# Batched two-attention transformer block with stencil update and conditioned normalisation

A Trainium2 kernel in raw Bass, and a series of changes to it. Each change is traced through the code, then its result is given.

The kernel runs 32 batches as up to six interleaved Python generators, each passing a 256 by 256 activation through normalisation, biased attention, a stencil update, causal attention and feed-forward layers. An `Engine` object wraps each queue: every compute call increments that engine's current semaphore, a DMA increments its slot's by 16, and the returned token (semaphore, count, estimated time) is what later instructions wait for. SBUF tiles and PSUM banks circulate through `Ring` lists, where `put` stores the tokens of a buffer's last users and the next user waits for them. Attention is split into eight stages from `stack` to `product`, which `in_turn` lets each head group enter in numbered order. Estimated times only choose which generator issues next; ordering on the chip rests on the semaphore counts.

## The inputs

The reference program's inputs, by name, type and shape:

~~~text
x: float32 [32, 256, 256]
condB_t: float32 [32]
itok_B_34_63: int32 [32]
fside_Bx16xSxS_0: float32 [32, 16, 256, 256]
condB_dt: float32 [32]
condB_gatescore: float32 [32]
mask_Bx1xSxS_bk0: bool [32, 1, 256, 256]
L0_cond_W1: float32 [128, 512]
L0_cond_b1: float32 [512]
L0_cond_W2: float32 [512, 512]
L0_cond_b2: float32 [512]
L0_cond_Wsc: float32 [512, 256]
L0_cond_bsc: float32 [256]
L0_cond_Wsh: float32 [512, 256]
L0_cond_bsh: float32 [256]
L0_cond_gamma: float32 [256, 256]
L0_cond_beta: float32 [256, 256]
L0_cond_W_in: float32 [256, 256]
L0_cond_b_in: float32 [256]
L0_cond_W_out: float32 [256, 256]
L0_cond_b_out: float32 [256]
L1_cond_W_ada: float32 [256, 512]
L1_cond_b_ada: float32 [512]
L1_cond_Wq: float32 [256, 256]
L1_cond_bq: float32 [256]
L1_cond_Wk: float32 [256, 256]
L1_cond_bk: float32 [256]
L1_cond_Wv: float32 [256, 256]
L1_cond_bv: float32 [256]
L1_cond_Wo: float32 [256, 256]
L1_cond_bo: float32 [256]
L1_cond_W1: float32 [256, 1024]
L1_cond_b1: float32 [1024]
L1_cond_W2: float32 [1024, 256]
L1_cond_b2: float32 [256]
L1_cond_g2: float32 [256]
L1_cond_beta2: float32 [256]
L2_cond_A_grid: float32 [2, 256, 256]
L2_cond_B_grid: float32 [3, 256, 256]
L3_cond_Wq: float32 [256, 256]
L3_cond_bq: float32 [256]
L3_cond_Wk: float32 [256, 256]
L3_cond_bk: float32 [256]
L3_cond_Wv: float32 [256, 256]
L3_cond_bv: float32 [256]
L3_cond_Wo: float32 [256, 256]
L3_cond_bo: float32 [256]
L3_cond_W1: float32 [256, 1024]
L3_cond_b1: float32 [1024]
L3_cond_W2: float32 [1024, 256]
L3_cond_b2: float32 [256]
L3_cond_gamma1: float32 [256]
L3_cond_beta1: float32 [256]
L3_cond_gamma2: float32 [256]
L3_cond_beta2: float32 [256]
~~~

## The kernel

This version passes the check below. Parts that the changes do not touch are left out, as marked.

~~~python
import math
from contextlib import ExitStack
import numpy as np
import concourse.bass as bass
from concourse import mybir
F32 = mybir.dt.float32
F32R = mybir.dt.float32r
BF16 = mybir.dt.bfloat16
FP16 = mybir.dt.float16
U8 = mybir.dt.uint8
I32 = mybir.dt.int32
ALU = mybir.AluOpType
ACT = mybir.ActivationFunctionType
AX = mybir.AxisListType
NEG = -1.0e30
EPS = 1e-5
COLS = {}
_n = 0
for _name, _k in (("b_in", 2), ("bq1", 2), ("bk1", 2), ("bf1", 8), ("bq3", 2), ("bk3", 2), ("bf3", 8),
                  ("g2", 2), ("beta2", 2), ("ga1", 2), ("be1", 2), ("ga2", 2), ("be2", 2),
                  ("c1", 4), ("c2", 4), ("csc", 2), ("csh", 2), ("ada", 4),
                  ("fr0", 1), ("ph0", 1), ("pi0", 1), ("fr1", 1)):
    COLS[_name] = (_n, _n + _k)
    _n += _k
NCOL = _n
ROWS = {n: i for i, n in enumerate(("b_out", "bv1", "bo1", "b21", "bv3", "bo3", "b23"))}
SQUARE = {n: 8192 + 512 * i for i, n in enumerate(("W_in", "W_out", "o1", "o3", "q1", "k1", "v1", "q3", "k3", "v3"))}
class Engine:
    def __init__(self, eng, new_sem, name, cost, delay):
        self.eng, self.new_sem, self.name, self.cost, self.delay = eng, new_sem, name, cost, delay
        self.table = None
        self.seen = {}
        self.sem, self.count, self.n_sems = None, 0, 0
        self.at = 0.0
    def wait(self, tokens):
        for sem, value, _ in tokens:
            if self.seen.get(sem.name, 0) < value:
                self.seen[sem.name] = value
                self.eng.wait_ge(sem, value)
    def when(self, tokens, cost):
        self.at = max([self.at, *(x[2] for x in tokens)]) + cost
        return self.at
    def __call__(self, tokens, fn, cost=None, table=None):
        self.wait(tokens)
        cost = self.cost if cost is None else cost
        if table not in (None, self.table):
            self.table, cost = table, cost + 1.28
        if self.sem is None or self.count >= 4000:
            self.sem, self.count = self.new_sem(f"s_{self.name}{self.n_sems}"), 0
            self.n_sems += 1
        self.count += 1
        fn(self.eng).then_inc(self.sem, 1)
        return (self.sem, self.count, self.when(tokens, cost) + self.delay)
    def go(self, tokens, fn, cost=None, table=None):
        yield max([0.0, *(x[2] for x in tokens)]), self
        return self(tokens, fn, cost, table)
    def send(self, tokens, slot, out, in_, more=False, lag=2.3):
        yield max([0.0, *(x[2] for x in tokens)]), self
        return self.dma(tokens, slot, out, in_, more, lag)
    def dma(self, tokens, slot, out, in_, more=False, lag=2.3):
        self.wait(tokens if more else [*tokens, (slot[0], slot[1], 0.0)])
        slot[1] += 16
        self.eng.dma_start(out, in_).then_inc(slot[0], 16)
        return (slot[0], slot[1], self.when(tokens, self.cost) + lag)
class Buf:
    def __init__(self, t):
        self.t, self.free = t, []
class Ring:
    def __init__(self, tensors):
        self.bufs = [Buf(t) for t in tensors]
    def get(self):
        while not self.bufs:
            yield None
        return self.bufs.pop(0)
    def put(self, buf, tokens):
        buf.free = list(tokens)
        self.bufs.append(buf)
class Shared(Ring):
    def __init__(self, tensors, most):
        super().__init__(tensors)
        self.most, self.oldest, self.held, self.owner = most, 0, {}, {}
    def get(self, b):
        while not self.bufs or b != self.oldest and len(self.bufs) - 1 < self.most - self.held.get(self.oldest, 0):
            yield None
        buf = self.bufs.pop(0)
        self.held[b] = self.held.get(b, 0) + 1
        assert self.held[b] <= self.most
        self.owner[id(buf)] = b
        return buf
    def put(self, buf, tokens):
        self.held[self.owner[id(buf)]] -= 1
        super().put(buf, tokens)
def build(nc, A, OUT, scr, NB=32, NS=6):
    ctx = ExitStack()
    with ctx:
        def sb(name, shape, dt=F32):
            return ctx.enter_context(nc.sbuf_tensor(name, shape, dt))
        def sem(name):
            return ctx.enter_context(nc.semaphore(name))
        def slot(name):
            return [sem(name), 0]
        PE, DV, AC, PL, SP = (Engine(e, sem, n, c, s) for e, n, c, s in (
            (nc.tensor, "pe", 1.31, 0.2), (nc.vector, "dve", 0.6, 0.15), (nc.scalar, "act", 0.52, 0.17),
            (nc.gpsimd, "pool", 1.23, 0.12), (nc.sync, "sp", 0.65, 0.0)))
        Wf = sb("Wf", [128, 4 * 2048 + len(SQUARE) * 512])
        ident = sb("ident", [128, 128])
        ones = sb("ones", [128, 128])
        gT, bT = sb("gT", [128, 512]), sb("bT", [128, 512])
        cA0, cB0, cP, cM, cB, cH = (sb(n, [128, 512]) for n in ("cA0", "cB0", "cP", "cM", "cB", "cH"))
        er, eg = sb("er", [128, 16]), sb("eg", [128, 16])
        Gm = sb("Gm", [128, 1024])
        rows = sb("rows", [128, len(ROWS) * 256])
        cols = sb("cols", [128, NCOL])
        caus = sb("caus", [128, 256])
        mh = sb("mh", [128, 2])
        hs, hb = sb("hs", [128, 2, 32]), sb("hb", [128, 2, 32])
        dtb, gtb = sb("dtb", [128, 32]), sb("gtb", [128, 32])
        MU = [sb(f"MU{i}", [128, 512], U8) for i in range(2)]
        MN = sb("MN", [128, 512], BF16)
        BT = [sb(f"BT{i}", [128, 1024]) for i in range(3)]
        Qs = [sb(f"Qs{i}", [128, 512], F32R) for i in range(2)]
        Ks = [sb(f"Ks{i}", [128, 1024], F32R) for i in range(2)]
        U = Shared([sb(f"U{i}", [128, 512]) for i in range(34)], 8)
        SM = Ring([sb(f"SM{i}", [128, 16]) for i in range(8)])
        PB = Ring([sb(f"PB{i}", [128, 512]) for i in range(4)])
        PH = Ring([sb(f"PH{i}", [128, 512], FP16) for i in range(4)])
        PO = Ring([sb(f"PO{i}", [128, 512], FP16) for i in range(4)])
        VP = Ring([sb(f"VP{i}", [128, 2 * 16 * 52], BF16) for i in range(3)])
        mx = [sb(f"mx{i}", [128, 64]) for i in range(2)]
        RD = Ring([sb(f"RD{i}", [128, 128]) for i in range(2)])
        bank = [ctx.enter_context(nc.psum_tensor(f"bank{i}", [128, 512], F32)) for i in range(8)]
        LB, SB_, TB, VB = Ring(bank[0:3]), Ring(bank[3:5]), Ring(bank[5:7]), Ring(bank[7:8])
# ... lines 133 to 141 left out
        d_out = [slot(f"d_out{i}") for i in range(2)]
        def col(name, i=0):
            a = COLS[name][0] + i
            return cols[:, a:a + 1]
        def row(name):
            return rows[:, ROWS[name] * 256:ROWS[name] * 256 + 256]
        def row2(name):
            return row(name).unsqueeze(1).broadcast_to([128, 2, 256])
        def v2(t):
            return t[:, :].rearrange("p (a n) -> p a n", a=2)
        def f32(t):
            return t[:, :].bitcast(F32)
        def wide(v):
            return v.unsqueeze(1).broadcast_to([128, 2, 256])
# ... lines 156 to 159 left out
        t_caus = PL([t_c0], lambda e: e.affine_select(out=caus[:, 128:256], in_=caus[:, 128:256],
                                                      compare_op=ALU.is_ge, fill=NEG, base=0,
                                                      pattern=[[-1, 128]], channel_multiplier=1))
        t_ones = DV([], lambda e: e.memset(ones[:, :], 1.0 / 128))
        t_mh = DV([], lambda e: e.memset(mh[:, :], -0.5))
        t_kz = []
        for i in range(len(Qs)):
            t_kz.append(DV([], lambda e, i=i: e.memset(f32(Ks[i]), 0.0)))
            t_kz.append(DV([], lambda e, i=i: e.memset(f32(Qs[i]), 0.0)))
        for vp in VP.bufs:
            vp.free = [DV([], lambda e, t=vp.t: e.memset(t[:, :], 1.0))]
        for n, (o, a) in enumerate(((cols[:, :], A["cols"]), (dtb[:, :], A["dt"].unsqueeze(0).broadcast_to([128, 32])),
                     (gtb[:, :], A["gate"].unsqueeze(0).broadcast_to([128, 32])))):
            t_cols = SP.dma([], d_cst[0], o, a, n > 0)
        a, z = COLS["bf1"]
        t_cols = DV([t_cols], lambda e: e.tensor_scalar(cols[:, a:z], cols[:, a:z], 0.5, None, ALU.mult))
        for n in ("bq1", "bq3"):
            a, z = COLS[n]
            t_cols = DV([t_cols], lambda e: e.tensor_scalar(cols[:, a:z], cols[:, a:z], 0.25, None, ALU.mult))
        def run(g):
            try:
                while True:
                    next(g)
            except StopIteration as e:
                return e.value
        def embed(xc, t_in, freq, phase, phase2, out, n):
# ... lines 186 to 188 left out
            c3 = 2 * math.pi - c1 - c2
            t = DV([t_in, t_cols] + sm[0].free, lambda e: e.tensor_scalar(e0, xc, freq, None, ALU.mult))
            t = DV([t] + sm[2].free, lambda e: e.tensor_scalar(y, e0, 1 / (2 * math.pi), phase, ALU.mult, ALU.add))
            t = DV([t] + sm[1].free, lambda e: e.tensor_scalar(k, y, 12582912.0, 12582912.0, ALU.add, ALU.subtract))
            for c in (c1, c2, c3):
                t = DV([t], lambda e, c=c: e.scalar_tensor_tensor(out=e0, in0=k, scalar=-c, in1=e0,
# ... lines 195 to 201 left out
        def half_silu(z, t_z, out):
            h = run(U.get(0))
            n = z.shape[-1]
            t = AC([t_z] + h.free, lambda e: e.activation(h.t[:, 0:n], z, ACT.Tanh))
            t = DV([t], lambda e: e.scalar_tensor_tensor(out=out, in0=h.t[:, 0:n], scalar=1.0, in1=z,
                                                         op0=ALU.add, op1=ALU.mult))
            U.put(h, [t])
            return t
# ... lines 210 to 242 left out
        t_e1 = embed(tv[:, 7, :], t, col("fr1"), 0.25, math.pi / 2, em[:, 2, :], 32)
        def small_lin(waits, n_out, n_k, weight, rhs, evac):
            b = run(LB.get())
            for m in range(n_out):
                def mm(e, m=m):
                    for k in range(n_k):
                        last = e.matmul(b.t[:, m * 32:m * 32 + 32], weight(k, m), rhs(k),
                                        start=(k == 0), stop=(k == n_k - 1))
                    return last
                t = PE(waits + b.free, mm)
            t = evac(b.t, t)
            LB.put(b, [t])
            return t
        def evac_half(name, n, dst, plus):
            def go(ps, t):
                for m in range(n):
                    t2 = DV([t, t_cols], lambda e, m=m: e.tensor_scalar(dst[:, m, :], ps[:, m * 32:m * 32 + 32],
                                                                        col(name, m), plus, ALU.add, ALU.mult))
                return t2
            return go
# ... lines 263 to 279 left out
        b_ = run(LB.get())
        def mm(e):
            for k in range(2):
                last = e.matmul(b_.t[0:32, :], hc[:, 8 + k, :], CWA[k].t[:, :],
                                start=(k == 0), stop=(k == 1))
            return last
# ... lines 286 to 296 left out
        def load_x():
            for b in range(NB):
                while b > state["started"] + 1:
                    yield None
                xt = yield from U.get(b)
                t = yield from SP.send(xt.free, d_x[b % 2], xt.t[:, :], A["xT"][b])
                t_x[b] = (xt, t)
        def edges(t, base):
            v = t[:, :].rearrange("p (a n) -> p a n", a=2)
            return [v[:, :, 252 * i:252 * i + 4] for i in range(2)]
        def e4(t, i):
            return t.rearrange("p (a i j) -> p a i j", a=2, i=2)[:, :, i, :]
        def several(b, n):
            got = []
            for _ in range(n):
                got.append((yield from U.get(b)))
            return got
        late = {}
        def load_rest():
# ... lines 316 to 338 left out
            for x in s:
                U.put(x, [t_cf])
            late["w3"] = yield from SP.send([], d_w[0], Wf[:, 4096:8192], A["wf"][:, 4096:8192])
            late["stencil"] = t_G, t_cf
        def lin_T(name, X, waits):
            b = yield from LB.get()
            a = SQUARE[name]
            def mm(e):
                for m in range(2):
                    for k in range(2):
                        w = Wf[:, a + k * 256 + m * 128:a + k * 256 + m * 128 + 128]
                        last = e.matmul(b.t[:, m * 256:m * 256 + 256], w, X.t[:, k * 256:k * 256 + 256],
                                        start=(k == 0), stop=(k == 1))
                return last
            return b, (yield from PE.go(waits + [t_wf] + b.free, mm, 1.8))
        def lin_N(name, X, waits):
            b = yield from LB.get()
            a = SQUARE[name]
            def mm(e):
                for m in range(2):
                    for k in range(2):
                        x = X.t[:, k * 256 + m * 128:k * 256 + m * 128 + 128]
                        last = e.matmul(b.t[:, m * 256:m * 256 + 256], x, Wf[:, a + k * 256:a + k * 256 + 256],
                                        start=(k == 0), stop=(k == 1))
                return last
            return b, (yield from PE.go(waits + [t_wf] + b.free, mm, 1.8))
        def split(u, t_u, h):
            hi, lo = (x.t[:, :].bitcast(F32R) for x in (h, u))
            t = yield from AC.go([t_u] + h.free, lambda e: e.activation(hi, u.t[:, :], ACT.Copy))
            return (yield from PL.go([t], lambda e: e.tensor_tensor(lo, u.t[:, :], h.t[:, :], ALU.subtract)))
        def turn(x, t_x):
            b = yield from LB.get()
            def mm(e):
                for d in range(2):
                    for s in range(2):
                        last = e.transpose(b.t[:, d * 256 + s * 128:d * 256 + s * 128 + 128],
                                           x[:, s * 256 + d * 128:s * 256 + d * 128 + 128], ident[:, :])
                return last
            return b, (yield from PE.go([t_x, t_id] + b.free, mm, 0.48))
        def rstd(v, out, t_v):
            t = yield from PL.go([t_v], lambda e: e.tensor_scalar(out, v, EPS, 1.0, ALU.add, ALU.mult), 0.15)
            return (yield from PL.go([t, t_mh], lambda e: e.tensor_tensor(out, out, mh[:, 0:out.shape[-1]], ALU.pow), 0.57))
        def norm_tokens(x, t_x, out, w_out):
            m = yield from SM.get()
            st, mv, rs = m.t[:, 0:12], m.t[:, 12:16], None
            for s in range(2):
                t = yield from DV.go([t_x] + m.free, lambda e, s=s: e.bn_stats(st[:, s * 6:s * 6 + 6], x[:, s * 256:s * 256 + 256]), 0.35)
            for s in range(2):
                t2 = yield from DV.go([t], lambda e, s=s: e.bn_aggr(mv[:, s * 2:s * 2 + 2], st[:, s * 6:s * 6 + 6]), 0.1)
            t = yield from rstd(mv[:, 1:4:2], st[:, 0:2], t2)
            for s in range(2):
                t3 = yield from DV.go([t] + w_out, lambda e, s=s: e.tensor_scalar(
                    out[:, s * 256:s * 256 + 256], x[:, s * 256:s * 256 + 256], mv[:, 2 * s:2 * s + 1],
                    st[:, s:s + 1], ALU.subtract, ALU.mult), 0.32)
            SM.put(m, [t3])
            return t3
        def norm_all(x, t_x, b, release):
            u = yield from U.get(b)
            h = yield from U.get(b)
            m = yield from SM.get()
            st, mv, g, v, rs = m.t[:, 0:6], m.t[:, 6:8], m.t[:, 8:10], m.t[:, 10:11], m.t[:, 11:12]
            t = yield from DV.go([t_x] + m.free, lambda e: e.bn_stats(st, x[:, :]))
            t = yield from DV.go([t], lambda e: e.bn_aggr(mv, st), 0.1)
            t = yield from DV.go([t], lambda e: e.scalar_tensor_tensor(out=mv[:, 1:2], in0=mv[:, 0:1], scalar=mv[:, 0:1],
                                                         in1=mv[:, 1:2], op0=ALU.mult, op1=ALU.add), 0.1)
            k = yield from LB.get()
            t = yield from PE.go([t, t_ones] + k.free, lambda e: e.matmul(k.t[:, 0:2], ones[:, :], mv, start=True, stop=True), 0.15)
            t = yield from DV.go([t], lambda e: e.tensor_copy(g, k.t[:, 0:2]), 0.15)
            LB.put(k, [t])
            t = yield from DV.go([t], lambda e: e.scalar_tensor_tensor(out=v, in0=g[:, 0:1], scalar=g[:, 0:1], in1=g[:, 1:2],
                                                         op0=ALU.mult, op1=ALU.subtract), 0.1)
            t = yield from DV.go([t], lambda e: e.tensor_scalar(v, v, -1.0, None, ALU.mult), 0.1)
            t_rs = yield from rstd(v, rs, t)
            t = yield from DV.go([t, t_gb] + u.free, lambda e: e.scalar_tensor_tensor(
                out=u.t[:, :], in0=x[:, :], scalar=g[:, 0:1], in1=gT[:, :], op0=ALU.subtract, op1=ALU.mult))
            release(t)
            t = yield from DV.go([t, t_rs], lambda e: e.scalar_tensor_tensor(
                out=u.t[:, :], in0=u.t[:, :], scalar=rs, in1=bT[:, :], op0=ALU.mult, op1=ALU.add))
            SM.put(m, [t])
            for d in range(2):
                t2 = yield from DV.go([t, t_hs, t_hb], lambda e, d=d: e.tensor_scalar(
                    u.t[:, d * 256:d * 256 + 256], u.t[:, d * 256:d * 256 + 256], hs[:, d, b:b + 1],
                    hb[:, d, b:b + 1], ALU.mult, ALU.add), 0.32)
            t = yield from AC.go([t2] + h.free, lambda e: e.activation(h.t[:, :], u.t[:, :], ACT.Tanh), None, "exp")
            t = yield from DV.go([t], lambda e: e.scalar_tensor_tensor(out=u.t[:, :], in0=h.t[:, :], scalar=1.0, in1=u.t[:, :],
                                                         op0=ALU.add, op1=ALU.mult))
            U.put(h, [t])
            return u, t
        live, done = [], set()
        def add(rank, generator):
            live.append([rank, None, generator])
        n_st, n_bt, loaded = len(Qs), len(BT), {}
        state = {"n": 0, "stage": [0] * 8, "bt": {}, "mx": [[], []], "mu": [[], []], "stacked": 0,
                 "st": [list(t_kz) for _ in Qs], "btfree": [[] for _ in BT], "turn": 0, "started": -1}
        def load_biases():
            for n in range(8 * NB):
                i = n % n_bt
                if n % 8 == 0:
                    m = n // 8 % 2
                    while state["mu"][m] is None:
                        yield None
                    loaded["mask"] = yield from SP.send(state["mu"][m], d_m[m], MU[m][:, :], A["mask"][n // 8])
                    state["mu"][m] = None
                while state["btfree"][i] is None:
                    yield None
                w, state["btfree"][i] = state["btfree"][i], None
                loaded[n] = (yield from SP.send(w, d_bt[i], BT[i][:, :], A["bias"][n // 8, n % 8],
                                                 lag=5.0)), loaded["mask"]
        def mask_biases():
            last = []
            for n in range(8 * NB):
                while n not in loaded:
                    yield None
                m = n // 8 % 2
                bt = v2(BT[n % n_bt])
                t_b, t_m = loaded.pop(n)
                if n % 8 == 0:
                    t_mn = yield from PL.go([t_m, *last], lambda e: e.tensor_scalar(MN[:, :], MU[m][:, :], NEG, None, ALU.mult),
                                            1.9)
                    state["mu"][m] = [t_mn]
                t = yield from PL.go([t_b, t_mn], lambda e: e.tensor_tensor(
                    bt, bt, MN[:, :].unsqueeze(1).broadcast_to([128, 2, 512]), ALU.add), 2.1)
                state["bt"][n], last = t, [t]
        def heads(x, b, ctx_, V, Qt, Kt, waits):
            causal = x == 3
            if not causal:
                state["turn"] = b + 1
            number = state["n"]
            state["n"] += 1
            mxt, mx_i = mx[number % 2], number % 2
            t_q, t_k, t_v = waits
            stacks = {}
            pairs = [(j, et) for j in range(4) for et in range(2)]
# ... lines 472 to 494 left out
            def until(ready):
                while not ready():
                    yield None
            def score(n):
                j, et = pairs[n]
                yield from until(lambda: j in stacks)
                t_st, i = stacks[j]
                k2 = Ks[i][0:96, et * 512:et * 512 + 512].rearrange("p (h k) -> p h k", h=2)
                for q in range(2):
                    sbk = yield from SB_.get()
                    w = 128 if causal and q == 0 else 256
                    def mm(e):
                        o = sbk.t[:, 0:2 * w].rearrange("p (h k) -> p h k", h=2)
                        return e.matmul(o, Qs[i][0:96, et * 256 + q * 128:et * 256 + q * 128 + 128], k2[:, :, 0:w],
                                        start=True, stop=True)
                    t = yield from PE.go([t_st] + sbk.free, mm, 0.22)
                    banks.append((sbk, t, w))
                if et == 1:
                    state["st"][i] = [t]
            def bias(n):
                if not causal:
                    nb = 8 * b + n
                    yield from until(lambda: nb in state["bt"])
                    bt, t_b = BT[nb % n_bt], state["bt"].pop(nb)
                for q in range(2):
                    yield from until(lambda: banks)
                    pb = yield from PB.get()
                    sbk, t, w = banks.pop(0)
                    tms = []
                    for h in range(2):
                        c = 4 * n + 2 * q + h
                        if causal:
                            add_, tb = (caus[:, 128:256] if q == 0 else caus[:, :]), t_caus
                        else:
                            add_, tb = bt[:, h * 512 + q * 256:h * 512 + q * 256 + 256], t_b
                        o = pb.t[:, h * 256:h * 256 + w]
                        tms.append((yield from DV.go(
                            [t, tb] + pb.free + state["mx"][mx_i],
                            lambda e: e.tensor_tensor_reduce(o, sbk.t[:, h * w:h * w + w], add_, -1.0, 3.0e38,
                                                             ALU.add, ALU.min, mxt[:, c:c + 1]),
                            0.335 if w == 256 else 0.2)))
                    SB_.put(sbk, tms[1:])
                    sums.append((pb, tms, w))
                if not causal:
                    state["btfree"][nb % n_bt] = tms[1:]
            def exponent(n):
                for q in range(2):
                    yield from until(lambda: sums)
                    pb, tms, w = sums.pop(0)
                    te = []
                    for h in range(2):
                        c, o = 4 * n + 2 * q + h, pb.t[:, h * 256:h * 256 + w]
                        te.append((yield from AC.go([tms[h]], lambda e: e.activation(
                            o, o, ACT.Exp, scale=-1.0, bias=mxt[:, c:c + 1]), 0.4 if w == 256 else 0.29, "exp")))
                    probs.setdefault(n, []).append((pb, te))
                if n == 7:
                    state["mx"][mx_i] = te[1:]
            def flip(n):
                yield from until(lambda: len(probs.get(n, ())) == 2)
                P = probs.pop(n)
                for h in range(2):
                    tb = yield from TB.get()
                    def mm(e):
                        for c, (k, q) in enumerate(blocks):
                            last = e.transpose(tb.t[:, c * 128:c * 128 + 128],
                                               P[q][0].t[:, h * 256 + k * 128:h * 256 + k * 128 + 128], ident[:, :])
                        return last
                    t = yield from PE.go([P[0][1][h], P[1][1][h], t_id] + tb.free, mm, 0.12 * len(blocks))
                    turned.append((tb, t))
                for pb, _ in P:
                    PB.put(pb, [t])
            def high(n):
                for h in range(2):
                    yield from until(lambda: turned)
                    ph = yield from PH.get()
                    tb, t = turned.pop(0)
                    th = yield from AC.go([t] + ph.free, lambda e: e.activation(ph.t[:, 0:w_all], tb.t[:, 0:w_all],
                                                                                ACT.Copy), 0.36 if causal else 0.46)
                    highs.append((tb, ph, th))
            def low(n):
                for h in range(2):
                    yield from until(lambda: highs)
                    po = yield from PO.get()
                    tb, ph, th = highs.pop(0)
                    tl = yield from DV.go([th] + po.free, lambda e: e.tensor_tensor(
                        po.t[:, 0:w_all], tb.t[:, 0:w_all], ph.t[:, 0:w_all], ALU.subtract), 0.47 if causal else 0.6)
                    TB.put(tb, [tl])
                    pieces.setdefault(n, []).append((ph, po, th, tl))
            def product(n):
                j, et = pairs[n]
                yield from until(lambda: len(pieces.get(n, ())) == 2)
                if et == 0:
                    pv["b"] = yield from VB.get()
                vb = pv["b"]
                for h, (ph, po, th, tl) in enumerate(pieces.pop(n)):
                    head = 8 * et + 2 * j + h
                    def mm(e):
                        for q in range(2):
                            ks = [(c, k) for c, (k, qq) in enumerate(blocks) if qq == q]
                            o = (q * 4 + et * 2 + h) * 64
                            for i, (c, k) in enumerate(ks):
                                vv = V.t[:, (k * 16 + head) * 52:(k * 16 + head) * 52 + 49]
                                e.matmul(vb.t[:, o:o + 49], ph.t[:, c * 128:c * 128 + 128], vv,
                                         start=(i == 0), stop=False)
                                last = e.matmul(vb.t[:, o:o + 49], po.t[:, c * 128:c * 128 + 128], vv,
                                                start=False, stop=(i == len(ks) - 1))
                        return last
                    t = yield from PE.go([th, tl, t_v] + vb.free, mm, 0.025 * 2 * len(blocks))
                    PH.put(ph, [t])
                    PO.put(po, [t])
                if et == 1:
                    m = yield from SM.get()
                    u = yield from RD.get()
                    pvv = vb.t[:, :].rearrange("p (g c) -> p g c", c=64)
                    t1 = yield from DV.go([t] + m.free, lambda e: e.reciprocal(m.t[:, 0:8].unsqueeze(2), pvv[:, :, 48:49]), 0.12)
                    red = u.t[:, 0:128].rearrange("p (g d) -> p g d", d=16)
                    t2 = yield from DV.go([t] + u.free, lambda e: e.tensor_reduce(
                        red, pvv[:, :, 0:48].rearrange("p g (k d) -> p g d k", k=3), AX.X, ALU.add), 0.47)
                    VB.put(vb, [t1, t2])
                    o = ctx_.t[:, :].rearrange("p (a c) -> p a c", a=4)[:, :, 32 * j:32 * j + 32]\
                        .rearrange("p a (h d) -> p a h d", h=2)
                    t3 = yield from DV.go([t1, t2] + ctx_.free, lambda e: e.tensor_tensor(
                        o, u.t[:, 0:128].rearrange("p (a h d) -> p a h d", a=4, h=2),
                        m.t[:, 0:8].rearrange("p (a h) -> p a h", a=4).unsqueeze(3).broadcast_to([128, 4, 2, 16]),
# ... lines 619 to 621 left out
                    pv["t"] = t3
            stages = (score, bias, exponent, flip, high, low, product)
            def in_turn(k):
                while state["stage"][k] != number:
                    yield None
                if k == 0:
                    yield from stack()
                else:
                    assert state["stage"][3] >= number - 1
                    for n in range(len(pairs)):
                        yield from stages[k - 1](n)
                state["stage"][k] += 1
            for k in range(8):
                add(0 if k == 0 else 1 - 0.01 * k + 0.001 * b, in_turn(k))
            while state["stage"][7] <= number:
                yield None
            VP.put(V, [pv["t"]])
            return ctx_, pv["t"]
        def qkv(x, b, h, t_h):
            while x == 1 and state["turn"] != b:
# ... lines 642 to 644 left out
            V = yield from VP.get()
            res, toks = [], []
            for i, (name, sc) in enumerate((("q", 0.25), ("k", 1.0))):
                u, hi = us[i], us[2 + i]
                k, t = yield from lin_T(f"{name}{x}", h, [t_h])
                for m in range(2):
                    t2 = yield from AC.go([t, t_cols] + u.free, lambda e: e.activation(
                        u.t[:, m * 256:m * 256 + 256], k.t[:, m * 256:m * 256 + 256], ACT.Identity,
                        scale=sc, bias=col(f"b{name}{x}", m)), 0.36)
                LB.put(k, [t2])
                t3 = yield from split(u, t2, hi)
                res.append((hi, u))
                toks.append(t3)
            k, t = yield from lin_N(f"v{x}", h, [t_h])
            u = h
            t2 = yield from DV.go([t, t_rows], lambda e: e.tensor_tensor(v2(u.t), v2(k.t), row2(f"bv{x}"), ALU.add))
            LB.put(k, [t2])
            for s in range(2):
                vs = V.t[:, s * 832:s * 832 + 832].rearrange("p (h c) -> p h c", c=52)
                us = u.t[:, s * 256:s * 256 + 256].rearrange("p (h d) -> p h d", d=16)
                ta = yield from AC.go([t2] + V.free, lambda e, vs=vs, us=us: e.activation(vs[:, :, 0:16], us, ACT.Copy), 0.31)
                tb = yield from PL.go([ta], lambda e, vs=vs, us=us: e.tensor_tensor(us, us, vs[:, :, 0:16], ALU.subtract), 0.63)
                tc = yield from AC.go([tb], lambda e, vs=vs, us=us: e.activation(vs[:, :, 16:32], us, ACT.Copy), 0.31)
                td = yield from PL.go([tc], lambda e, vs=vs, us=us: e.tensor_tensor(vs[:, :, 32:48], us, vs[:, :, 16:32],
                                                                      ALU.subtract), 0.63)
            U.put(u, [td])
            return ctx_, V, res[0], res[1], (toks[0], toks[1], td)
        def proj_out(b, name, c, t_c, res, t_res):
            h = yield from U.get(b)
            k, t = yield from turn(c.t, t_c)
            U.put(c, [t])
            t = yield from AC.go([t] + h.free, lambda e: e.activation(h.t[:, :], k.t[:, :], ACT.Copy))
            LB.put(k, [t])
            k, t = yield from lin_N(name, h, [t])
            U.put(h, [t])
            t = yield from DV.go([t, t_res], lambda e: e.tensor_tensor(res.t[:, :], k.t[:, :], res.t[:, :], ALU.add))
            LB.put(k, [t])
            return t
        def ffn(x, b, h, t_h, w1, w2, bias):
            while f"w{x}" not in late:
                yield None
# ... lines 686 to 688 left out
            for g in range(4):
                k, a = (yield from LB.get()), act[g]
                def mm(e):
                    for f in range(2):
                        for d in range(2):
                            c = w1 * 2048 + d * 1024 + (2 * g + f) * 128
                            last = e.matmul(k.t[:, f * 256:f * 256 + 256], Wf[:, c:c + 128],
                                            h.t[:, d * 256:d * 256 + 256], start=(d == 0), stop=(d == 1))
                    return last
# ... lines 698 to 721 left out
            for g in range(4):
                a = act[g]
                def mm(e):
                    for f in range(2):
                        for q in range(2):
                            c = w2 * 2048 + (2 * g + f) * 256
                            last = e.matmul(acc.t[:, q * 256:q * 256 + 256],
                                            a.t[:, f * 256 + q * 128:f * 256 + q * 128 + 128], Wf[:, c:c + 256],
                                            start=(g == 0 and f == 0 and q == 0), stop=(g == 3 and f == 1),
                                            skip_group_check=True)
                    return last
                t = yield from PE.go([ts[g], t_wf] + acc.free, mm, 1.8)
                U.put(a, [t])
            return acc, t
        def scaled_turn(b, x, t_x, gn, bn):
            h = yield from U.get(b)
            k, t = yield from turn(x.t, t_x)
            U.put(x, [t])
            for d in range(2):
                t2 = yield from AC.go([t, t_cols] + h.free, lambda e, d=d: e.activation(
                    h.t[:, d * 256:d * 256 + 256], k.t[:, d * 256:d * 256 + 256], ACT.Identity,
                    scale=col(gn, d), bias=col(bn, d)), 0.45)
            LB.put(k, [t2])
            return h, t2
        def stream(b):
# ... lines 747 to 794 left out
            def inner(x, a, z):
                return v2(x)[:, :, a:z]
# ... lines 797 to 803 left out
            def edge(coef, out, t_out):
                ts = []
                for q in range(2):
                    ev = e4(s.t[:, 0:16], q)
                    ta = yield from DV.go([t_f, t_cf] + s.free, lambda e, q=q, ev=ev: e.tensor_tensor(ev, edges(f.t, 0)[q],
                                                                                  e4(coef[:, :], q), ALU.mult), 0.08)
                    ts.append((yield from DV.go([ta, t_out], lambda e, q=q, ev=ev: e.tensor_reduce(
                        v2(out)[:, :, 255 * q:255 * q + 1], ev.unsqueeze(2), AX.X, ALU.add), 0.08)))
                return ts
# ... lines 813 to 817 left out
            t_re = yield from edge(er, r.t, t_r)
            t_h = yield from PL.go([t_f, t_rr], lambda e: e.tensor_tensor(p.t[:, :], f.t[:, :], cH[:, :], ALU.mult))
            t_a = yield from PL.go([t_f, t_rr], lambda e: e.tensor_tensor(m.t[:, :], f.t[:, :], cA0[:, :], ALU.mult))
            t_w1 = yield from DV.go([t_h] + w1.free, lambda e: e.tensor_tensor(inner(w1.t, 1, 255), inner(p.t, 2, 256),
                                                                 inner(p.t, 0, 254), ALU.subtract))
            t_we = yield from edge(eg, w1.t, t_re[1])
            SM.put(s, t_we)
            t_w1 = yield from DV.go([t_a, t_w1] + t_we, lambda e: e.tensor_tensor(w1.t[:, :], w1.t[:, :], m.t[:, :], ALU.subtract))
            U.put(m, [t_w1])
            t_w2 = yield from PL.go([t_f, t_w1], lambda e: e.tensor_tensor(p.t[:, :], f.t[:, :], cB0[:, :], ALU.mult))
            k = yield from LB.get()
            def mm(e):
                for q in range(2):
                    n = 0
                    for a, w in ((0, w1), (1, p)):
                        for kt in range(2):
                            c = a * 512 + kt * 256 + q * 128
                            last = e.matmul(k.t[:, q * 256:q * 256 + 256], Gm[:, c:c + 128],
                                            w.t[:, kt * 256:kt * 256 + 256], start=(n == 0), stop=(n == 3))
                            n += 1
                return last
            t = yield from PE.go([t_w1, t_w2, t_G] + k.free, mm, 3.8)
            for q in (w1, p):
                U.put(q, [t])
            t = yield from DV.go([t, t_rr] + t_re, lambda e: e.tensor_tensor(r.t[:, :], k.t[:, :], r.t[:, :], ALU.add))
            LB.put(k, [t])
            t = yield from DV.go([t, t_cols], lambda e: e.scalar_tensor_tensor(out=r.t[:, :], in0=r.t[:, :], scalar=dtb[:, b:b + 1],
                                                                 in1=f.t[:, :], op0=ALU.mult, op1=ALU.add))
            t_f = yield from DV.go([t, t_w2], lambda e: e.tensor_scalar(f.t[:, :], r.t[:, :], 0.0, None, ALU.max), 0.34)
            t = yield from norm_tokens(f.t, t_f, r.t, [])
            h, t = yield from scaled_turn(b, r, t, "ga1", "be1")
            y = yield from U.get(b)
            t_r = yield from PL.go([t_f, t_rows] + y.free, lambda e: e.tensor_tensor(v2(y.t), v2(f.t), row2("bo3"), ALU.add))
            w = yield from qkv(3, b, h, t)
            c, t = yield from heads(3, b, *w)
# ... lines 853 to 868 left out
        def batches(first, me):
            for b in range(first, NB, NS):
                me[0] = 2 + 0.001 * b
                yield from stream(b)
# ... lines 873 to 879 left out
        while live:
# ... lines 881 to 903 left out
            elif not moved:
                raise AssertionError("the streams wait for each other")
        SP.wait([(x[0], x[1], 0.0) for x in (*d_out, d_scr)])
def _tiles(a, p=128):
    k = a.shape[0] // p
    return np.ascontiguousarray(a.reshape(k, p, a.shape[1]).transpose(1, 0, 2)).reshape(p, -1)
def _cols(v):
    return v.reshape(-1, 128).T
def _layout(i):
# ... lines 913 to 927 left out
    G = np.zeros((256, 256), f)
# ... lines 929 to 937 left out
    B = i["x"].shape[0]
# ... lines 939 to 964 left out
def kernel(**inputs):
# ... lines 966 to 968 left out
    B = arrays["in_x"].shape[0]
    nc = bacc.Bacc("TRN2", target_bir_lowering=False, num_devices=1)
    A = {n[3:]: nc.dram_tensor(n, a.shape, mybir.dt.from_np(a.dtype), kind="ExternalInput").ap()
         for n, a in arrays.items()}
    out = nc.dram_tensor("out_0", (B, 128, 512), F32, kind="ExternalOutput").ap()
    scr = nc.dram_tensor("ada_rows", (32, 512), F32, kind="Internal").ap()
# ... lines 975 to 979 left out
~~~

## The check

Each version is built for the chip and then run in the instruction-level simulator with its race detector on. The run must end, and the outputs must be finite and agree with the reference within bounds. A version can fail by a data race (a PSUM bank conflict among them), a semaphore race, a deadlock, NaN or inf, wrong values, a read of memory that it has not written, or a refusal by the build. The simulator fills memory that was never written with NaN and refuses most reads of bytes that still belong to an earlier tile.

## Change 1, to the kernel above

~~~diff
--- before.py
+++ after.py
@@ -101,7 +101,7 @@
             return [sem(name), 0]
         PE, DV, AC, PL, SP = (Engine(e, sem, n, c, s) for e, n, c, s in (
             (nc.tensor, "pe", 1.31, 0.2), (nc.vector, "dve", 0.6, 0.15), (nc.scalar, "act", 0.52, 0.17),
-            (nc.gpsimd, "pool", 1.23, 0.12), (nc.sync, "sp", 0.65, 0.0)))
+            (nc.gpsimd, "pool", 1.23, 0.12), (nc.sync, "sp", 0.6, 0.0)))
         Wf = sb("Wf", [128, 4 * 2048 + len(SQUARE) * 512])
         ident = sb("ident", [128, 128])
         ones = sb("ones", [128, 128])
@@ -823,21 +823,23 @@
             t_we = yield from edge(eg, w1.t, t_re[1])
             SM.put(s, t_we)
             t_w1 = yield from DV.go([t_a, t_w1] + t_we, lambda e: e.tensor_tensor(w1.t[:, :], w1.t[:, :], m.t[:, :], ALU.subtract))
-            U.put(m, [t_w1])
             t_w2 = yield from PL.go([t_f, t_w1], lambda e: e.tensor_tensor(p.t[:, :], f.t[:, :], cB0[:, :], ALU.mult))
+            t_v = yield from PL.go([t_w1, t_w2], lambda e: e.tensor_tensor(m.t[0:32, 256:512], p.t[0:32, 256:512],
+                                                                           w1.t[0:32, 256:512], ALU.add), 0.65)
+            t_v = yield from PL.go([t_w1, t_w2], lambda e: e.tensor_tensor(m.t[64:128, 0:256], p.t[64:128, 0:256],
+                                                                           w1.t[64:128, 0:256], ALU.subtract), 0.65)
             k = yield from LB.get()
             def mm(e):
-                for q in range(2):
-                    n = 0
-                    for a, w in ((0, w1), (1, p)):
-                        for kt in range(2):
-                            c = a * 512 + kt * 256 + q * 128
-                            last = e.matmul(k.t[:, q * 256:q * 256 + 256], Gm[:, c:c + 128],
-                                            w.t[:, kt * 256:kt * 256 + 256], start=(n == 0), stop=(n == 3))
-                            n += 1
+                for q, near in ((0, slice(0, 32)), (1, slice(64, 128))):
+                    o, c = k.t[:, q * 256:q * 256 + 256], q * 384
+                    e.matmul(o, Gm[:, c:c + 128], w1.t[:, q * 256:q * 256 + 256], start=True, stop=False)
+                    e.matmul(o, Gm[:, 512 + c:512 + c + 128], p.t[:, q * 256:q * 256 + 256], start=False, stop=False)
+                    z = 512 + (1 - q) * 256 + q * 128
+                    last = e.matmul(o, Gm[near, z:z + 128], m.t[near, (1 - q) * 256:(1 - q) * 256 + 256],
+                                    start=False, stop=True)
                 return last
-            t = yield from PE.go([t_w1, t_w2, t_G] + k.free, mm, 3.8)
-            for q in (w1, p):
+            t = yield from PE.go([t_w1, t_w2, t_v, t_G] + k.free, mm, 2.85)
+            for q in (w1, p, m):
                 U.put(q, [t])
             t = yield from DV.go([t, t_rr] + t_re, lambda e: e.tensor_tensor(r.t[:, :], k.t[:, :], r.t[:, :], ALU.add))
             LB.put(k, [t])
~~~

The change computes the `Gm` product in three matmuls per half instead of four, folding both cross terms into one operand that two Pool instructions write into `m`, and retimes `SP`. Two things are to be checked: whether each replaced off-diagonal `Gm` block equals plus or minus its partner and is zero outside `near`, and whether the single `t_v` handed to `PE.go` covers both writes of `m`.

For `q=0` the dropped blocks start at `Gm` columns 256 and 768, and `z` is 768, used with `p` plus `w1` on partitions 0–31. For `q=1` they start at 128 and 640, and `z` is 640, used with `p` minus `w1` on partitions 64–127. The indices select the cross blocks; what these hold bears on values only.

Both writes of `m` increment Pool's semaphore, and the second token carries the higher count, so `PE.go` is ordered after both. The writes themselves wait for no Pool work issued after `t_w2`. A full-width Pool instruction, such as the `BT` add of `mask_biases`, serves partitions 64–79 through core 4; one starting at partition 64, whose cores are counted from its own first partition, serves them through core 0.

The subtract's `PL.go` yields before issuing and waits only for `[t_w1, t_w2]`. A `BT` add issued after `t_w2` is covered by neither token. The Trainium skill's GPSIMD page says consecutive Pool instructions are no barrier between cores, so core 0 can read partitions 64–79 while core 4 still reads them: a race, although the buffers differ.

Verdict: it fails with a data race.

Result: the version failed with a data race.

~~~text
RaceCondition: Serialization hazard (Pool instruction with Q7 core 4 reading SBUF partitions 64-79 then Pool instruction with Q7 core 0 reading SBUF partitions 64-79): the earlier instruction is Pool instruction #145 and engine Pool is only synchronized with Pool instructions through #142 when the current instruction issues; two Q7 cores both reading, or both writing, the same 16 SBUF partitions at the same time can corrupt data and hang the Pool engine (seen on trn2 hardware). Make the Pool engine wait for the earlier instruction's completion before it issues the current one.
Earlier instruction:
I-3639 :  PL TensorTensor wait:S[d_bt1]>=192 out=[dt.float32@BT1_set:[[1024, 128], [1, 1024]]] in=[dt.float32@BT1_set:[[1024, 128], [1, 1024]], dt.bfloat16@MN_set:[[512, 128], [0, 2], [1, 512]]] op=AluOpType.add  update:S[s_pool0]++1
[cut]
~~~

## Change 2, to the kernel above

~~~diff
--- before.py
+++ after.py
@@ -559,7 +559,7 @@
                             last = e.transpose(tb.t[:, c * 128:c * 128 + 128],
                                                P[q][0].t[:, h * 256 + k * 128:h * 256 + k * 128 + 128], ident[:, :])
                         return last
-                    t = yield from PE.go([P[0][1][h], P[1][1][h], t_id] + tb.free, mm, 0.12 * len(blocks))
+                    t = yield from PE.go([P[0][1][h], P[1][1][h], t_id] + tb.free, mm, 0.115 * len(blocks))
                     turned.append((tb, t))
                 for pb, _ in P:
                     PB.put(pb, [t])
@@ -599,7 +599,7 @@
                                 last = e.matmul(vb.t[:, o:o + 49], po.t[:, c * 128:c * 128 + 128], vv,
                                                 start=False, stop=(i == len(ks) - 1))
                         return last
-                    t = yield from PE.go([th, tl, t_v] + vb.free, mm, 0.025 * 2 * len(blocks))
+                    t = yield from PE.go([th, tl, t_v] + vb.free, mm, 0.04 * 2 * len(blocks))
                     PH.put(ph, [t])
                     PO.put(po, [t])
                 if et == 1:
@@ -632,7 +632,7 @@
                         yield from stages[k - 1](n)
                 state["stage"][k] += 1
             for k in range(8):
-                add(0 if k == 0 else 1 - 0.01 * k + 0.001 * b, in_turn(k))
+                add(0 if k == 0 else 1, in_turn(k))
             while state["stage"][7] <= number:
                 yield None
             VP.put(V, [pv["t"]])
@@ -648,9 +648,9 @@
                 u, hi = us[i], us[2 + i]
                 k, t = yield from lin_T(f"{name}{x}", h, [t_h])
                 for m in range(2):
-                    t2 = yield from AC.go([t, t_cols] + u.free, lambda e: e.activation(
-                        u.t[:, m * 256:m * 256 + 256], k.t[:, m * 256:m * 256 + 256], ACT.Identity,
-                        scale=sc, bias=col(f"b{name}{x}", m)), 0.36)
+                    t2 = yield from DV.go([t, t_cols] + u.free, lambda e, m=m: e.tensor_scalar(
+                        u.t[:, m * 256:m * 256 + 256], k.t[:, m * 256:m * 256 + 256], col(f"b{name}{x}", m), sc,
+                        ALU.add, ALU.mult), 0.35)
                 LB.put(k, [t2])
                 t3 = yield from split(u, t2, hi)
                 res.append((hi, u))
~~~

The change moves the evacuation of `lin_T` in `qkv` from `AC` to `DV` as add-then-multiply, gives the later `heads` stages one rank, and alters two cost estimates. Two things are to be checked: whether the assertion on `state["stage"][3]` and the ring hand-offs hold with equal ranks, and whether the `bq1` and `bq3` columns reach the new `tensor_scalar` at the scale its operation order needs.

Each `in_turn(k)` enters only when `state["stage"][k]` equals `number`. Once `score` of the preceding number has ended, at least 14 of its 16 banks have come back through `bias`, since `SB_` holds 2. `PB` holds 4, so `flip` has returned at least 10 of that number's buffers, which `exponent` had to process first. Hence `state["stage"][3] >= number - 1` follows from counts, whatever the ranks. `SB_`, `PB`, `TB`, `PH` and `PO` each pass from an earlier stage to a later one, so equal ranks close no circle.

Set-up multiplies the `bq1` and `bq3` columns by 0.25. The activation computed `scale * in + bias`, that is 0.25·x + 0.25·b, with this pre-scaled column. The new `tensor_scalar` applies `ALU.add, ALU.mult`: it adds the column, already 0.25·b, and then multiplies the sum by `sc`, 0.25 for `"q"`.

The query becomes 0.25·x + 0.0625·b, so its bias has a quarter of the required weight. Keys have `sc` 1.0 and unscaled columns and are unaffected. Both attentions therefore score wrong queries, and the output departs from the reference.

Verdict: it gives wrong values.

Result: the version gave wrong values.

~~~text
output 0 (32, 256, 256): relative error 6.928e-02 (under 2e-2 is asked for); farthest at (17, 0, 131): 2.5660719871520996 for 3.1738169193267822
~~~

## Change 3, to the kernel above

~~~diff
--- before.py
+++ after.py
@@ -101,7 +101,7 @@
             return [sem(name), 0]
         PE, DV, AC, PL, SP = (Engine(e, sem, n, c, s) for e, n, c, s in (
             (nc.tensor, "pe", 1.31, 0.2), (nc.vector, "dve", 0.6, 0.15), (nc.scalar, "act", 0.52, 0.17),
-            (nc.gpsimd, "pool", 1.23, 0.12), (nc.sync, "sp", 0.65, 0.0)))
+            (nc.gpsimd, "pool", 1.23, 0.12), (nc.sync, "sp", 0.6, 0.0)))
         Wf = sb("Wf", [128, 4 * 2048 + len(SQUARE) * 512])
         ident = sb("ident", [128, 128])
         ones = sb("ones", [128, 128])
@@ -402,7 +402,7 @@
             t = yield from DV.go([t], lambda e: e.scalar_tensor_tensor(out=mv[:, 1:2], in0=mv[:, 0:1], scalar=mv[:, 0:1],
                                                          in1=mv[:, 1:2], op0=ALU.mult, op1=ALU.add), 0.1)
             k = yield from LB.get()
-            t = yield from PE.go([t, t_ones] + k.free, lambda e: e.matmul(k.t[:, 0:2], ones[:, :], mv, start=True, stop=True), 0.15)
+            t = yield from PE.go([t, t_ones] + k.free, lambda e: e.matmul(k.t[:, 0:2], ones[:, :], mv, start=True, stop=True), 0.45)
             t = yield from DV.go([t], lambda e: e.tensor_copy(g, k.t[:, 0:2]), 0.15)
             LB.put(k, [t])
             t = yield from DV.go([t], lambda e: e.scalar_tensor_tensor(out=v, in0=g[:, 0:1], scalar=g[:, 0:1], in1=g[:, 1:2],
@@ -418,7 +418,7 @@
             for d in range(2):
                 t2 = yield from DV.go([t, t_hs, t_hb], lambda e, d=d: e.tensor_scalar(
                     u.t[:, d * 256:d * 256 + 256], u.t[:, d * 256:d * 256 + 256], hs[:, d, b:b + 1],
-                    hb[:, d, b:b + 1], ALU.mult, ALU.add), 0.32)
+                    hb[:, d, b:b + 1], ALU.mult, ALU.add), 0.2)
             t = yield from AC.go([t2] + h.free, lambda e: e.activation(h.t[:, :], u.t[:, :], ACT.Tanh), None, "exp")
             t = yield from DV.go([t], lambda e: e.scalar_tensor_tensor(out=u.t[:, :], in0=h.t[:, :], scalar=1.0, in1=u.t[:, :],
                                                          op0=ALU.add, op1=ALU.mult))
@@ -454,10 +454,10 @@
                 t_b, t_m = loaded.pop(n)
                 if n % 8 == 0:
                     t_mn = yield from PL.go([t_m, *last], lambda e: e.tensor_scalar(MN[:, :], MU[m][:, :], NEG, None, ALU.mult),
-                                            1.9)
+                                            0.6)
                     state["mu"][m] = [t_mn]
                 t = yield from PL.go([t_b, t_mn], lambda e: e.tensor_tensor(
-                    bt, bt, MN[:, :].unsqueeze(1).broadcast_to([128, 2, 512]), ALU.add), 2.1)
+                    bt, bt, MN[:, :].unsqueeze(1).broadcast_to([128, 2, 512]), ALU.add), 2.45)
                 state["bt"][n], last = t, [t]
         def heads(x, b, ctx_, V, Qt, Kt, waits):
             causal = x == 3
@@ -507,7 +507,7 @@
                         o = sbk.t[:, 0:2 * w].rearrange("p (h k) -> p h k", h=2)
                         return e.matmul(o, Qs[i][0:96, et * 256 + q * 128:et * 256 + q * 128 + 128], k2[:, :, 0:w],
                                         start=True, stop=True)
-                    t = yield from PE.go([t_st] + sbk.free, mm, 0.22)
+                    t = yield from PE.go([t_st] + sbk.free, mm, 0.24)
                     banks.append((sbk, t, w))
                 if et == 1:
                     state["st"][i] = [t]
~~~

The change alters only cost estimates: those of `SP`, the `ones` matmul and scale-shift in `norm_all`, the two Pool steps of `mask_biases`, and the matmul in `score`. Two things are to be checked: whether the cost argument stays out of every semaphore wait and increment, and whether the emission order these estimates produce lets `in_turn` and the rings `LB`, `SB_` and `U` always advance.

`Engine.__call__` attaches `then_inc(self.sem, 1)` and returns `(self.sem, self.count, self.when(tokens, cost) + self.delay)`. `cost` reaches only `self.at` and that third field, and `wait` discards the field in `for sem, value, _ in tokens`. `dma` uses `self.cost` in the same way and always adds 16. Every producer count therefore stays required. A token exists only after its producer was issued, so all waits point backwards in emission order and the queues cannot block one another.

Ring loops test lists, never times. `SB_` has 2 banks and `PB` 4 buffers, so when `score` of one number has ended, `flip` has returned at least 10 of its 16 `PB` buffers; the assertion on `state["stage"][3]` holds in any order. `norm_all` takes its `LB` bank last and holds it across one PE and one DV step. `Shared.get` refuses another batch whenever fewer than 8 minus the oldest batch's holding would remain of the 34 `U` buffers, so the oldest batch can always reach 8. The other `LB` holders whose release is printed also request nothing more while they hold a bank, so these rings close no circle.

Verdict: it passes the check.

Result: the version passed the check.

## Change 4, to the kernel above

~~~diff
--- before.py
+++ after.py
@@ -442,8 +442,7 @@
                 while state["btfree"][i] is None:
                     yield None
                 w, state["btfree"][i] = state["btfree"][i], None
-                loaded[n] = (yield from SP.send(w, d_bt[i], BT[i][:, :], A["bias"][n // 8, n % 8],
-                                                 lag=5.0)), loaded["mask"]
+                loaded[n] = (yield from SP.send(w, d_bt[i], BT[i][:, :], A["bias"][n // 8, n % 8])), loaded["mask"]
         def mask_biases():
             last = []
             for n in range(8 * NB):
@@ -454,10 +453,10 @@
                 t_b, t_m = loaded.pop(n)
                 if n % 8 == 0:
                     t_mn = yield from PL.go([t_m, *last], lambda e: e.tensor_scalar(MN[:, :], MU[m][:, :], NEG, None, ALU.mult),
-                                            1.9)
+                                            0.6)
                     state["mu"][m] = [t_mn]
                 t = yield from PL.go([t_b, t_mn], lambda e: e.tensor_tensor(
-                    bt, bt, MN[:, :].unsqueeze(1).broadcast_to([128, 2, 512]), ALU.add), 2.1)
+                    bt, bt, MN[:, :].unsqueeze(1).broadcast_to([128, 2, 512]), ALU.add), 2.45)
                 state["bt"][n], last = t, [t]
         def heads(x, b, ctx_, V, Qt, Kt, waits):
             causal = x == 3
@@ -507,7 +506,7 @@
                         o = sbk.t[:, 0:2 * w].rearrange("p (h k) -> p h k", h=2)
                         return e.matmul(o, Qs[i][0:96, et * 256 + q * 128:et * 256 + q * 128 + 128], k2[:, :, 0:w],
                                         start=True, stop=True)
-                    t = yield from PE.go([t_st] + sbk.free, mm, 0.22)
+                    t = yield from PE.go([t_st] + sbk.free, mm, 0.24)
                     banks.append((sbk, t, w))
                 if et == 1:
                     state["st"][i] = [t]
@@ -532,7 +531,7 @@
                             [t, tb] + pb.free + state["mx"][mx_i],
                             lambda e: e.tensor_tensor_reduce(o, sbk.t[:, h * w:h * w + w], add_, -1.0, 3.0e38,
                                                              ALU.add, ALU.min, mxt[:, c:c + 1]),
-                            0.335 if w == 256 else 0.2)))
+                            0.35 if w == 256 else 0.22)))
                     SB_.put(sbk, tms[1:])
                     sums.append((pb, tms, w))
                 if not causal:
@@ -545,7 +544,7 @@
                     for h in range(2):
                         c, o = 4 * n + 2 * q + h, pb.t[:, h * 256:h * 256 + w]
                         te.append((yield from AC.go([tms[h]], lambda e: e.activation(
-                            o, o, ACT.Exp, scale=-1.0, bias=mxt[:, c:c + 1]), 0.4 if w == 256 else 0.29, "exp")))
+                            o, o, ACT.Exp, scale=-1.0, bias=mxt[:, c:c + 1]), 0.37 if w == 256 else 0.26, "exp")))
                     probs.setdefault(n, []).append((pb, te))
                 if n == 7:
                     state["mx"][mx_i] = te[1:]
~~~

The change drops the `lag=5.0` of the bias loads in `load_biases` and alters cost estimates in `mask_biases`, `score`, `bias` and `exponent`. Two things are to be checked: whether the Pool add still waits for the full `d_bt` count of its `BT` buffer whatever lag is estimated, and whether `MN`, `MU` and `BT` are rewritten only after their last readers under any resulting emission order.

`dma` executes `slot[1] += 16`, starts the transfer with `.then_inc(slot[0], 16)` and returns `slot[1]` as the count; `lag` is added only to the estimated time, which `wait` drops. The Pool add waits for `[t_b, t_mn]`, so it needs the full count on `d_bt[i]`. With `more` false, the next transfer on that slot first waits for the preceding count, so two transfers never mix increments. The add sees landed data at any lag.

`MN` is rewritten by an instruction waiting for `*last`, the newest add that read it; its Pool count includes the earlier adds. `MU[m]` is reloaded only after `state["mu"][m]` is no longer `None`, and the DMA waits for that `t_mn`, its only reader. `BT` has four DV reads per load. `btfree` receives the token of the last, and the Vector queue is strict FIFO, so it covers the other three.

Load `n` needs `bias` of load `n-3`, which needs add `n-3` and load `n-3`, all earlier in sequence. The two `mx` tiles rest on the assertion on `state["stage"][3]`, which the 2 `SB_` banks and 4 `PB` buffers guarantee: `score` of one number cannot end before `flip` has returned 10 of its 16 `PB` buffers. All these guards test lists and counts, so estimates do not change whether they hold.

Verdict: it passes the check.

Result: the version passed the check.

## Change 5, to the kernel above

~~~diff
--- before.py
+++ after.py
@@ -361,7 +361,7 @@
                         last = e.matmul(b.t[:, m * 256:m * 256 + 256], x, Wf[:, a + k * 256:a + k * 256 + 256],
                                         start=(k == 0), stop=(k == 1))
                 return last
-            return b, (yield from PE.go(waits + [t_wf] + b.free, mm, 1.8))
+            return b, (yield from PE.go(waits + [t_wf] + b.free, mm, 1.9))
         def split(u, t_u, h):
             hi, lo = (x.t[:, :].bitcast(F32R) for x in (h, u))
             t = yield from AC.go([t_u] + h.free, lambda e: e.activation(hi, u.t[:, :], ACT.Copy))
@@ -374,7 +374,7 @@
                         last = e.transpose(b.t[:, d * 256 + s * 128:d * 256 + s * 128 + 128],
                                            x[:, s * 256 + d * 128:s * 256 + d * 128 + 128], ident[:, :])
                 return last
-            return b, (yield from PE.go([t_x, t_id] + b.free, mm, 0.48))
+            return b, (yield from PE.go([t_x, t_id] + b.free, mm, 0.45))
         def rstd(v, out, t_v):
             t = yield from PL.go([t_v], lambda e: e.tensor_scalar(out, v, EPS, 1.0, ALU.add, ALU.mult), 0.15)
             return (yield from PL.go([t, t_mh], lambda e: e.tensor_tensor(out, out, mh[:, 0:out.shape[-1]], ALU.pow), 0.57))
@@ -389,7 +389,7 @@
             for s in range(2):
                 t3 = yield from DV.go([t] + w_out, lambda e, s=s: e.tensor_scalar(
                     out[:, s * 256:s * 256 + 256], x[:, s * 256:s * 256 + 256], mv[:, 2 * s:2 * s + 1],
-                    st[:, s:s + 1], ALU.subtract, ALU.mult), 0.32)
+                    st[:, s:s + 1], ALU.subtract, ALU.mult), 0.2)
             SM.put(m, [t3])
             return t3
         def norm_all(x, t_x, b, release):
@@ -402,7 +402,7 @@
             t = yield from DV.go([t], lambda e: e.scalar_tensor_tensor(out=mv[:, 1:2], in0=mv[:, 0:1], scalar=mv[:, 0:1],
                                                          in1=mv[:, 1:2], op0=ALU.mult, op1=ALU.add), 0.1)
             k = yield from LB.get()
-            t = yield from PE.go([t, t_ones] + k.free, lambda e: e.matmul(k.t[:, 0:2], ones[:, :], mv, start=True, stop=True), 0.15)
+            t = yield from PE.go([t, t_ones] + k.free, lambda e: e.matmul(k.t[:, 0:2], ones[:, :], mv, start=True, stop=True), 0.45)
             t = yield from DV.go([t], lambda e: e.tensor_copy(g, k.t[:, 0:2]), 0.15)
             LB.put(k, [t])
             t = yield from DV.go([t], lambda e: e.scalar_tensor_tensor(out=v, in0=g[:, 0:1], scalar=g[:, 0:1], in1=g[:, 1:2],
@@ -418,7 +418,7 @@
             for d in range(2):
                 t2 = yield from DV.go([t, t_hs, t_hb], lambda e, d=d: e.tensor_scalar(
                     u.t[:, d * 256:d * 256 + 256], u.t[:, d * 256:d * 256 + 256], hs[:, d, b:b + 1],
-                    hb[:, d, b:b + 1], ALU.mult, ALU.add), 0.32)
+                    hb[:, d, b:b + 1], ALU.mult, ALU.add), 0.2)
             t = yield from AC.go([t2] + h.free, lambda e: e.activation(h.t[:, :], u.t[:, :], ACT.Tanh), None, "exp")
             t = yield from DV.go([t], lambda e: e.scalar_tensor_tensor(out=u.t[:, :], in0=h.t[:, :], scalar=1.0, in1=u.t[:, :],
                                                          op0=ALU.add, op1=ALU.mult))
~~~

The change alters only cost estimates: those of the matmuls in `lin_N`, `turn` and `norm_all`, and of the final `tensor_scalar` steps in `norm_tokens` and `norm_all`. Two things are to be checked: whether every token carries the same semaphore dependence whatever cost is passed to `go`, and whether streams emitted in the resulting order still obtain and return `LB`, `SM` and `U` buffers without a circular wait.

`go` yields the latest token time and the engine, then calls `self(tokens, fn, cost, table)`. There `self.wait(tokens)` runs before `cost` is read, and `cost` feeds only `when`. The semaphore and count in a token come from `self.sem` and `self.count`, one increment per call. A cheaper `tensor_scalar` or dearer matmul can be issued at another moment but still waits for its operands' producers and its buffers' last users, all already issued, so no queue waits for a later one.

`norm_tokens` holds one of 8 `SM` buffers across DV and PL steps only, then calls `SM.put(m, [t3])`. `norm_all` takes two `U` buffers, one `SM` and then one `LB` bank, which goes back after a matmul and a copy. Banks from `turn` go back after AC activations in `proj_out` and `scaled_turn`; those from `lin_N` go back after a DV add. These holders of a bank request nothing more, so the order `U`, `SM`, `LB` has no circle. For `U`, `Shared.get` keeps free whatever the oldest batch lacks of its 8 out of 34, so that batch does not have to wait for another batch's `U` buffers.

Verdict: it passes the check.

Result: the version passed the check.
